# Setup phase rewritten: high butterfly stages as block-diagonal matmuls through DRAM regrouping, prepared in step with the first block's front half

A Trainium2 kernel in Tile, reviewed for correctness before it was run.

## The reference

~~~python
import numpy as np
import jax
import jax.numpy as jnp
def _softmax(x, axis=-1):
    return jax.nn.softmax(x, axis=axis)
def _gelu(x):
    return jax.nn.gelu(x, approximate=True)
def _silu(x):
    return jax.nn.silu(x)
def _sigmoid(x):
    return jax.nn.sigmoid(x)
def _layernorm(x, axis=-1, eps=1e-05):
    m = jnp.mean(x, axis=axis, keepdims=True)
    v = jnp.var(x, axis=axis, keepdims=True)
    return (x - m) / jnp.sqrt(v + eps)
def _scatter_add(tgt, idx, src, axis=0):
    return tgt.at[idx].add(src)
def _segment_sum(src, seg, n):
    return jax.ops.segment_sum(src, seg, n)
kernel_name = 'mk_decoder_preln_d1_seqx_r2_3ebc81'
def setup_inputs(seed: int=0):
    np.random.seed(seed)
    _w = jnp.asarray
    def _rec_inputs():
        import jax
        import jax.numpy as jnp
        _rk = jax.random.key(seed)
        x = -0.0002928 + 1 * jax.random.normal(jax.random.fold_in(_rk, 1), (4, 2048, 512), jnp.float32)
        _lenS = 2048 - jax.random.randint(jax.random.fold_in(_rk, 7), (4,), 0, max(1, 2048 // 4) + 1, jnp.int32)
        _lenS2 = 77 - jax.random.randint(jax.random.fold_in(_rk, 8), (4,), 0, max(1, 77 // 4) + 1, jnp.int32)
        _ctx_1024P = jax.random.normal(jax.random.fold_in(_rk, 11), (4, 16, 512), jnp.float32)
        _ctx_1024c = jax.random.dirichlet(jax.random.fold_in(_rk, 511), 0.3 * jnp.ones((16,), jnp.float32), (4, 77))
        _ctx_1024t = jnp.einsum('bsk,bkd->bsd', _ctx_1024c, _ctx_1024P)
        _ctx_1024t = _ctx_1024t * jax.lax.rsqrt(jnp.mean(jnp.square(_ctx_1024t)) + 1e-12) * 0.953939
        ctx_1024 = 4.13588e-05 + 0.999923 * (_ctx_1024t + 0.3 * jax.random.normal(jax.random.fold_in(_rk, 611), (4, 77, 512), jnp.float32))
        return (x, ctx_1024)
    x, ctx_1024 = _rec_inputs()
    def _L0_attn_setup():
        import math
        import jax, jax.numpy as jnp
        import numpy as np
        from numpy.linalg import eigh
        H_STATE = 64
        N_FEAT = 512
        P_BLOCKS = N_FEAT // H_STATE
        DT_MIN, DT_MAX = (0.001, 0.1)
        def make_DPLR_HiPPO(N):
            Pv = np.sqrt(1 + 2 * np.arange(N))
            A = Pv[:, None] * Pv[None, :]
            A = -(np.tril(A) - np.diag(np.arange(N)))
            Plr = np.sqrt(np.arange(N) + 0.5)
            S = A + Plr[:, None] * Plr[None, :]
            S_diag = np.diagonal(S)
            Lambda_real = np.mean(S_diag) * np.ones_like(S_diag)
            Lambda_imag, V = eigh(S * -1j)
            return (Lambda_real + 1j * Lambda_imag, V)
        key = jax.random.key(seed)
        k_x, k_dt = jax.random.split(key)
        T, B = (1024, 8)
        xs = jax.random.normal(k_x, (T, B, N_FEAT), dtype=jnp.float32)
        Lambda, V = make_DPLR_HiPPO(H_STATE)
        log_Lambda_real = jnp.log(-jnp.asarray(Lambda.real, dtype=jnp.float32))
        Lambda_imag = jnp.asarray(Lambda.imag, dtype=jnp.float32)
        V = jnp.asarray(V, dtype=jnp.complex64)
        Vinv = jnp.conj(V).T
        log_dt = jax.random.uniform(k_dt, (H_STATE,), dtype=jnp.float32) * (math.log(DT_MAX) - math.log(DT_MIN) + math.log(DT_MIN))
        return {'xs': xs, 'log_dt': log_dt, 'log_Lambda_real': log_Lambda_real, 'Lambda_imag': Lambda_imag, 'V': V, 'Vinv': Vinv}
    _L0_attn_all = _L0_attn_setup()
    _L0_attn_in = {k: v for k, v in _L0_attn_all.items() if k in ('log_dt', 'log_Lambda_real', 'Lambda_imag', 'V', 'Vinv')}
    del _L0_attn_all
    def _L0_xattn_setup():
        import jax, jax.numpy as jnp
        import numpy as np
        D_MODEL = 512
        N_HEADS = 16
        D_HEAD = D_MODEL // N_HEADS
        key = jax.random.key(seed)
        ks = jax.random.split(key, 6)
        query = jax.random.normal(ks[0], (2, 1024, D_MODEL), dtype=jnp.float32)
        context = jax.random.normal(ks[1], (2, 2048, D_MODEL), dtype=jnp.float32)
        s = 1.0 / np.sqrt(D_MODEL)
        Wq = jax.random.normal(ks[2], (D_MODEL, D_MODEL), dtype=jnp.float32) * s
        Wk = jax.random.normal(ks[3], (D_MODEL, D_MODEL), dtype=jnp.float32) * s
        Wv = jax.random.normal(ks[4], (D_MODEL, D_MODEL), dtype=jnp.float32) * s
        Wo = jax.random.normal(ks[5], (D_MODEL, D_MODEL), dtype=jnp.float32) * s
        return {'query': query, 'context': context, 'Wq': Wq, 'Wk': Wk, 'Wv': Wv, 'Wo': Wo}
    _L0_xattn_all = _L0_xattn_setup()
    _L0_xattn_in = {k: v for k, v in _L0_xattn_all.items() if k in ('Wq', 'Wk', 'Wv', 'Wo')}
    del _L0_xattn_all
    def _L0_ffn_setup():
        import jax, jax.numpy as jnp
        import numpy as np
        D_MODEL = 512
        EXPANSION = 4
        D_HIDDEN = D_MODEL * EXPANSION
        NUM_STAGES = int(np.log2(D_HIDDEN))
        def butterfly(y, weights, dim):
            lead = y.shape[:-1]
            for stage in range(weights.shape[0]):
                s = 2 ** stage
                nb = dim // (2 * s)
                yr = y.reshape(*lead, nb, 2, s)
                a = yr[..., 0, :]
                b = yr[..., 1, :]
                w = weights[stage].reshape(nb, s, 2, 2)
                na = w[..., 0, 0] * a + w[..., 0, 1] * b
                nb2 = w[..., 1, 0] * a + w[..., 1, 1] * b
                y = jnp.stack([na, nb2], axis=-2).reshape(*lead, dim)
            return y
        key = jax.random.key(seed)
        ks = jax.random.split(key, 6)
        B, S = (4, 1024)
        x = jax.random.normal(ks[0], (B, S, D_MODEL), jnp.float32)
        W_exp = jax.random.normal(ks[1], (D_MODEL, D_HIDDEN), jnp.float32) * 0.02
        b_exp = jnp.zeros((D_HIDDEN,), jnp.float32)
        up_weights = jax.random.normal(ks[2], (NUM_STAGES, D_HIDDEN // 2, 2, 2), jnp.float32) * 0.02
        up_bias = jnp.zeros((D_HIDDEN,), jnp.float32)
        down_weights = jax.random.normal(ks[3], (NUM_STAGES, D_HIDDEN // 2, 2, 2), jnp.float32) * 0.02
        W_con = jax.random.normal(ks[4], (D_HIDDEN, D_MODEL), jnp.float32) * 0.02
        b_con = jnp.zeros((D_MODEL,), jnp.float32)
        down_bias = jnp.zeros((D_MODEL,), jnp.float32)
        return dict(x=x, W_exp=W_exp, b_exp=b_exp, up_weights=up_weights, up_bias=up_bias, down_weights=down_weights, W_con=W_con, b_con=b_con, down_bias=down_bias)
    _L0_ffn_all = _L0_ffn_setup()
    _L0_ffn_in = {k: v for k, v in _L0_ffn_all.items() if k in ('W_exp', 'b_exp', 'up_weights', 'up_bias', 'down_weights', 'W_con', 'b_con', 'down_bias')}
    del _L0_ffn_all
    return {'x': x, 'ctx_1024': ctx_1024, 'L0_attn_log_dt': _L0_attn_in['log_dt'], 'L0_attn_log_Lambda_real': _L0_attn_in['log_Lambda_real'], 'L0_attn_Lambda_imag': _L0_attn_in['Lambda_imag'], 'L0_attn_V': _L0_attn_in['V'], 'L0_attn_Vinv': _L0_attn_in['Vinv'], 'L0_xattn_Wq': _L0_xattn_in['Wq'], 'L0_xattn_Wk': _L0_xattn_in['Wk'], 'L0_xattn_Wv': _L0_xattn_in['Wv'], 'L0_xattn_Wo': _L0_xattn_in['Wo'], 'L0_ffn_W_exp': _L0_ffn_in['W_exp'], 'L0_ffn_b_exp': _L0_ffn_in['b_exp'], 'L0_ffn_up_weights': _L0_ffn_in['up_weights'], 'L0_ffn_up_bias': _L0_ffn_in['up_bias'], 'L0_ffn_down_weights': _L0_ffn_in['down_weights'], 'L0_ffn_W_con': _L0_ffn_in['W_con'], 'L0_ffn_b_con': _L0_ffn_in['b_con'], 'L0_ffn_down_bias': _L0_ffn_in['down_bias']}
def reference(x, ctx_1024, L0_attn_log_dt, L0_attn_log_Lambda_real, L0_attn_Lambda_imag, L0_attn_V, L0_attn_Vinv, L0_xattn_Wq, L0_xattn_Wk, L0_xattn_Wv, L0_xattn_Wo, L0_ffn_W_exp, L0_ffn_b_exp, L0_ffn_up_weights, L0_ffn_up_bias, L0_ffn_down_weights, L0_ffn_W_con, L0_ffn_b_con, L0_ffn_down_bias):
    import jax
    import jax.numpy as jnp
    def _L0_attn_ref(xs, log_dt, log_Lambda_real, Lambda_imag, V, Vinv):
        import math
        import jax, jax.numpy as jnp
        import numpy as np
        from numpy.linalg import eigh
        H_STATE = 64
        N_FEAT = 512
        P_BLOCKS = N_FEAT // H_STATE
        DT_MIN, DT_MAX = (0.001, 0.1)
        def make_DPLR_HiPPO(N):
            Pv = np.sqrt(1 + 2 * np.arange(N))
            A = Pv[:, None] * Pv[None, :]
            A = -(np.tril(A) - np.diag(np.arange(N)))
            Plr = np.sqrt(np.arange(N) + 0.5)
            S = A + Plr[:, None] * Plr[None, :]
            S_diag = np.diagonal(S)
            Lambda_real = np.mean(S_diag) * np.ones_like(S_diag)
            Lambda_imag, V = eigh(S * -1j)
            return (Lambda_real + 1j * Lambda_imag, V)
        T, B = (xs.shape[0], xs.shape[1])
        shape = xs.shape
        x = xs.reshape(T, B, P_BLOCKS, H_STATE).astype(jnp.complex64)
        dt = jnp.exp(log_dt)
        Lambda_real = -jnp.exp(log_Lambda_real)
        A = jnp.exp((Lambda_real + 1j * Lambda_imag) * dt)
        Vinv_dt = Vinv * dt[:, None]
        u = jnp.einsum('hk,tbpk->tbph', Vinv_dt, x)
        def step(z, u_t):
            y = A * z + u_t
            z_new = jnp.einsum('hk,bpk->bph', V, y)
            return (z_new, z_new)
        z0 = jnp.zeros((B, P_BLOCKS, H_STATE), dtype=jnp.complex64)
        _, ys = jax.lax.scan(step, z0, u)
        return 2.0 * ys.real.reshape(shape)
    def _L0_xattn_ref(query, context, Wq, Wk, Wv, Wo):
        import jax, jax.numpy as jnp
        import numpy as np
        D_MODEL = 512
        N_HEADS = 16
        D_HEAD = D_MODEL // N_HEADS
        B, T_q, D = query.shape
        T_c = context.shape[1]
        Q = (query @ Wq.T).reshape(B, T_q, N_HEADS, D_HEAD)
        K = (context @ Wk.T).reshape(B, T_c, N_HEADS, D_HEAD)
        V = (context @ Wv.T).reshape(B, T_c, N_HEADS, D_HEAD)
        scale = jnp.sqrt(jnp.asarray(D_HEAD, dtype=query.dtype))
        scores = jnp.einsum('bqhd,bkhd->bhqk', Q, K) / scale
        attn = jax.nn.softmax(scores, axis=-1)
        out = jnp.einsum('bhqk,bkhd->bqhd', attn, V).reshape(B, T_q, D)
        return out @ Wo.T
    def _L0_ffn_ref(x, W_exp, b_exp, up_weights, up_bias, down_weights, W_con, b_con, down_bias):
        import jax, jax.numpy as jnp
        import numpy as np
        D_MODEL = 512
        EXPANSION = 4
        D_HIDDEN = D_MODEL * EXPANSION
        NUM_STAGES = int(np.log2(D_HIDDEN))
        def butterfly(y, weights, dim):
            lead = y.shape[:-1]
            for stage in range(weights.shape[0]):
                s = 2 ** stage
                nb = dim // (2 * s)
                yr = y.reshape(*lead, nb, 2, s)
                a = yr[..., 0, :]
                b = yr[..., 1, :]
                w = weights[stage].reshape(nb, s, 2, 2)
                na = w[..., 0, 0] * a + w[..., 0, 1] * b
                nb2 = w[..., 1, 0] * a + w[..., 1, 1] * b
                y = jnp.stack([na, nb2], axis=-2).reshape(*lead, dim)
            return y
        h = jnp.einsum('bsd,dh->bsh', x, W_exp) + b_exp
        h = butterfly(h, up_weights, D_HIDDEN)
        h = jax.nn.gelu(h + up_bias, approximate=False)
        h = butterfly(h, down_weights, D_HIDDEN)
        y = jnp.einsum('bsh,hd->bsd', h, W_con) + b_con
        return y + down_bias
    x = x + _L0_attn_ref(_layernorm(x, axis=-1), L0_attn_log_dt, L0_attn_log_Lambda_real, L0_attn_Lambda_imag, L0_attn_V, L0_attn_Vinv)
    x = x + _L0_xattn_ref(_layernorm(x, axis=-1), ctx_1024, L0_xattn_Wq, L0_xattn_Wk, L0_xattn_Wv, L0_xattn_Wo)
    x = x + _L0_ffn_ref(_layernorm(x, axis=-1), L0_ffn_W_exp, L0_ffn_b_exp, L0_ffn_up_weights, L0_ffn_up_bias, L0_ffn_down_weights, L0_ffn_W_con, L0_ffn_b_con, L0_ffn_down_bias)
    return x
_drawn_inputs = setup_inputs
def setup_inputs(seed=0):
    import zlib
    import numpy as np
    out = dict(_drawn_inputs(seed))
    spreads = {'L0_attn_log_Lambda_real': (-0.6931471824645996, 0.6),
     'L0_ffn_b_exp': (0.0, 0.1),
     'L0_ffn_up_bias': (0.0, 0.1),
     'L0_ffn_b_con': (0.0, 0.1),
     'L0_ffn_down_bias': (0.0, 0.1)}
    factors = {}
    for name, (base, spread) in spreads.items():
        noise = np.random.default_rng([zlib.crc32(name.encode()), seed]).standard_normal(out[name].shape)
        drawn = base * np.exp(spread * noise) if base else spread * noise
        out[name] = jnp.asarray(drawn.astype(out[name].dtype))
    for name, factor in factors.items():
        out[name] = (out[name] * factor).astype(out[name].dtype)
    return out
~~~

## The kernel before

This version passed the check below.

~~~python
import math
from contextlib import ExitStack
import numpy as np
import concourse.bass as bass
import concourse.tile as tile
from concourse import mybir
from concourse.masks import make_identity
from concourse._compat import with_exitstack
F32 = mybir.dt.float32
I32 = mybir.dt.int32
AF = mybir.ActivationFunctionType
ALU = mybir.AluOpType
AX = mybir.AxisListType
P = 128
T, B, D = 4, 2048, 512
NS = 64
NK, NH, DH = 77, 16, 32
HID = 2048
NC = D // P
NB = HID // P
NU = B // P
HC = D + 1
LOW = 7
HIGH = 4
LN_EPS = 1e-5
MAGIC = 12582912.0
def _f32(v):
    return float(np.float32(v))
def _split(v, bits, n):
    out = []
    for _ in range(n - 1):
        m, e = math.frexp(v)
        s = math.ldexp(math.trunc(m * 2.0 ** bits), e - bits)
        out.append(s)
        v -= s
    return out + [_f32(v)]
def _exp(nc, pool, out, x, n):
    k = pool.tile([NS, n], F32, tag=f"exp_k{n}", name="exp_k")
    r = pool.tile([NS, n], F32, tag=f"exp_r{n}", name="exp_r")
    p = pool.tile([NS, n], F32, tag=f"exp_p{n}", name="exp_p")
    ki = pool.tile([NS, n], I32, tag=f"exp_i{n}", name="exp_i")
    nc.vector.tensor_scalar(k, x, 1.0 / math.log(2.0), MAGIC, ALU.mult, ALU.add)
    nc.vector.tensor_scalar(k, k, -MAGIC, None, ALU.add)
    nc.vector.tensor_scalar(k, k, -126.0, 127.0, ALU.max, ALU.min)
    hi, lo = _split(math.log(2.0), 12, 2)
    nc.vector.scalar_tensor_tensor(r, k, -hi, x, ALU.mult, ALU.add)
    nc.vector.scalar_tensor_tensor(r, k, -lo, r, ALU.mult, ALU.add)
    nc.vector.tensor_scalar(p, r, 1.0 / math.factorial(8), None, ALU.mult)
    for i in range(7, 0, -1):
        nc.vector.scalar_tensor_tensor(p, p, 1.0 / math.factorial(i), r, ALU.add, ALU.mult)
    nc.vector.tensor_scalar(k, k, 127.0, 8388608.0, ALU.add, ALU.mult)
    nc.vector.tensor_copy(ki, k)
    nc.vector.scalar_tensor_tensor(out, p, 1.0, ki.bitcast(F32), ALU.add, ALU.mult)
def _recurrence_taps(nc, pool, psum, ssm_vec, ssm_vt, ssm_vinv, gt):
    vec = pool.tile([NS, 3], F32, name="vec")
    vt = pool.tile([NS, 3, NS], F32, name="vt")
    pz = pool.tile([NS, 2, 2 * NS], F32, tag="pz", bufs=2, name="pz")
    nc.sync.dma_start(out=vec, in_=ssm_vec)
    nc.sync.dma_start(out=vt[:, 0:2, :], in_=ssm_vt)
    nc.sync.dma_start(out=pz, in_=ssm_vinv)
    e = pool.tile([NS, 2], F32, name="e")
    _exp(nc, pool, e, vec[:, 0:2], 2)
    dt = e[:, 0:1]
    th = pool.tile([NS, 2], F32, name="th")
    nc.vector.tensor_tensor(th[:, 0:1], e[:, 1:2], dt, ALU.mult)
    nc.vector.tensor_scalar(th[:, 0:1], th[:, 0:1], -1.0, None, ALU.mult)
    nc.vector.tensor_tensor(th[:, 1:2], vec[:, 2:3], dt, ALU.mult)
    mag = pool.tile([NS, 1], F32, name="mag")
    _exp(nc, pool, mag, th[:, 0:1], 1)
    k = pool.tile([NS, 1], F32, name="k")
    r = pool.tile([NS, 2], F32, name="r")
    nc.vector.tensor_scalar(k, th[:, 1:2], 0.5 / math.pi, MAGIC, ALU.mult, ALU.add)
    nc.vector.tensor_scalar(k, k, -MAGIC, None, ALU.add)
    prev = th[:, 1:2]
    for c in _split(2.0 * math.pi, 8, 5):
        nc.vector.scalar_tensor_tensor(r[:, 0:1], k, -c, prev, ALU.mult, ALU.add)
        prev = r[:, 0:1]
    nc.vector.tensor_scalar(r[:, 0:1], r[:, 0:1], -3.1415925, 3.1415925, ALU.max, ALU.min)
    nc.vector.tensor_scalar(r[:, 1:2], r[:, 0:1], 0.5, None, ALU.mult)
    sn = pool.tile([NS, 2], F32, name="sn")
    nc.scalar.activation(sn, r, AF.Sin)
    az = pool.tile([NS, 2], F32, name="az")
    nc.vector.tensor_tensor(az[:, 0:1], sn[:, 1:2], sn[:, 1:2], ALU.mult)
    nc.vector.tensor_scalar(az[:, 0:1], az[:, 0:1], -2.0, 1.0, ALU.mult, ALU.add)
    nc.vector.tensor_tensor(az[:, 0:1], az[:, 0:1], mag, ALU.mult)
    nc.vector.tensor_tensor(az[:, 1:2], sn[:, 0:1], mag, ALU.mult)
    nc.vector.tensor_scalar(vt[:, 2, :], vt[:, 1, :], -1.0, None, ALU.mult)
    nc.vector.tensor_scalar(pz, pz, dt, None, ALU.mult)
    nc.gpsimd.memset(gt, 0.0)
    for j in range(T):
        ps = psum.tile([P, 512], F32, tag="f", name="ps_g")
        nc.tensor.matmul(ps[:, 0:NS], lhsT=pz[:, 0, :], rhs=vt[:, 0, :], start=True, stop=False)
        nc.tensor.matmul(ps[:, 0:NS], lhsT=pz[:, 1, :], rhs=vt[:, 2, :], start=False, stop=True)
        for h in range(2):
            q = slice(h * NS, (h + 1) * NS)
            nc.vector.tensor_scalar(gt[q, j, q], ps[q, 0:NS], 2.0, None, ALU.mult)
        if j == T - 1:
            break
        rr = psum.tile([P, 512], F32, tag="f", name="ps_rr")[0:NS, 0 : 2 * NS]
        ri = psum.tile([P, 512], F32, tag="f", name="ps_ri")[0:NS, 0 : 2 * NS]
        nc.tensor.matmul(rr, lhsT=vt[:, 0, :], rhs=pz[:, 0, :], start=True, stop=False)
        nc.tensor.matmul(rr, lhsT=vt[:, 2, :], rhs=pz[:, 1, :], start=False, stop=True)
        nc.tensor.matmul(ri, lhsT=vt[:, 0, :], rhs=pz[:, 1, :], start=True, stop=False)
        nc.tensor.matmul(ri, lhsT=vt[:, 1, :], rhs=pz[:, 0, :], start=False, stop=True)
        nxt = pool.tile([NS, 2, 2 * NS], F32, tag="pz", bufs=2, name="pz_next")
        ti = pool.tile([NS, 2, 2 * NS], F32, tag="ti", name="ti")
        nc.vector.tensor_scalar(ti[:, 0, :], ri, az[:, 1:2], None, ALU.mult)
        nc.vector.scalar_tensor_tensor(nxt[:, 0, :], rr, az[:, 0:1], ti[:, 0, :], ALU.mult, ALU.subtract)
        nc.vector.tensor_scalar(ti[:, 1, :], rr, az[:, 1:2], None, ALU.mult)
        nc.vector.scalar_tensor_tensor(nxt[:, 1, :], ri, az[:, 0:1], ti[:, 1, :], ALU.mult, ALU.add)
        pz = nxt
def _keys_values(nc, pool, psum, ctx_t, wk_t, wv_t, kbd, vsb):
    ct = pool.tile([P, NC, T * NK], F32, name="ct")
    wk = pool.tile([P, NC, D], F32, name="wk")
    wv = pool.tile([P, NC, D], F32, name="wv")
    nc.sync.dma_start(out=ct, in_=ctx_t.rearrange("(c p) k -> p c k", p=P))
    nc.sync.dma_start(out=wk, in_=wk_t.rearrange("(c p) e -> p c e", p=P))
    nc.sync.dma_start(out=wv, in_=wv_t.rearrange("(c p) e -> p c e", p=P))
    nc.gpsimd.memset(kbd, 0.0)
    for g in range(NC):
        ps = psum.tile([P, 512], F32, tag="h", name="ps_k")
        for c in range(NC):
            nc.tensor.matmul(ps[:, 0 : T * NK], lhsT=wk[:, c, g * P : (g + 1) * P], rhs=ct[:, c, :],
                             start=c == 0, stop=c == NC - 1)
        for j in range(4):
            q = slice(j * DH, (j + 1) * DH)
            nc.vector.tensor_copy(kbd[q, :, g, j * NK : (j + 1) * NK],
                                  ps[q, 0 : T * NK].rearrange("p (b k) -> p b k", b=T))
    for b in range(T):
        ps = psum.tile([P, 512], F32, tag="h", name="ps_v")
        for c in range(NC):
            nc.tensor.matmul(ps[0:NK, :], lhsT=ct[:, c, b * NK : (b + 1) * NK], rhs=wv[:, c, :],
                             start=c == 0, stop=c == NC - 1)
        nc.scalar.copy(vsb[:, b, :], ps[0:NK, :])
def _cross_stage(nc, pool, w, coef, q, transposed, cols):
    s = 2 ** q
    for hi in range(NB // (2 * s)):
        for lo in range(s):
            a, b, pi = hi * 2 * s + lo, hi * 2 * s + s + lo, hi * s + lo
            ab, ba = (2, 1) if transposed else (1, 2)
            ca, cb = coef[:, q, pi, 0:1], coef[:, q, pi, ab : ab + 1]
            da, db = coef[:, q, pi, ba : ba + 1], coef[:, q, pi, 3:4]
            ta = pool.tile([P, HC], F32, tag="ta", bufs=2, name="ta")
            tb = pool.tile([P, HC], F32, tag="tb", bufs=2, name="tb")
            nc.scalar.activation(ta[:, 0:cols], w[:, a, :], AF.Copy, scale=ca)
            nc.scalar.activation(tb[:, 0:cols], w[:, a, :], AF.Copy, scale=da)
            nc.vector.scalar_tensor_tensor(w[:, a, :], w[:, b, :], cb, ta[:, 0:cols], ALU.mult, ALU.add)
            nc.vector.scalar_tensor_tensor(w[:, b, :], w[:, b, :], db, tb[:, 0:cols], ALU.mult, ALU.add)
def _low_products(nc, low, transposed):
    e, off = low[:, 0 : 2 * NB], 2 * NB
    for s in range(1, LOW):
        n = 2 ** s
        w = low[:, off : off + NB * 2 * n]
        off += NB * 2 * n
        if transposed:
            v, old = w.rearrange("p (x c) -> p x c", c=2), e.unsqueeze(2).to_broadcast([P, NB * n, 2])
        else:
            v = w.rearrange("p (b r x) -> p b r x", b=NB, r=2)
            old = e.rearrange("p (b x) -> p b x", b=NB).unsqueeze(2).to_broadcast([P, NB, 2, n])
        nc.gpsimd.tensor_tensor(v, v, old, ALU.mult)
        e = w
    return e.rearrange("p (b x) -> p b x", b=NB)
def _up_weights(nc, pool, psum, ident, wexp_t, up_low, up_high, up_bias, wup, bias):
    t = pool.tile([P, NB, HC], F32, tag="t", name="t_up")
    low = pool.tile([P, NB * 2 * (P - 1)], F32, tag="lowc", name="low_up")
    high = pool.tile([P, HIGH, NB // 2, 4], F32, tag="highc", bufs=2, name="high_up")
    ub = pool.tile([P, NB], F32, name="ub")
    nc.sync.dma_start(out=low, in_=up_low)
    nc.sync.dma_start(out=high, in_=up_high)
    nc.sync.dma_start(out=ub, in_=up_bias)
    src = wexp_t.rearrange("(b p) d -> p b d", p=P)
    for i in range(4):
        nc.sync.dma_start(out=t[:, 4 * i : 4 * i + 4, :], in_=src[:, 4 * i : 4 * i + 4, :])
    e = _low_products(nc, low, False)
    for b in range(NB):
        ps = psum.tile([P, 512], F32, tag="h", name="ps_z")
        pb = psum.tile([P, 512], F32, tag="f", name="ps_zb")
        nc.tensor.matmul(ps, lhsT=e[:, b, :], rhs=t[:, b, 0:D], start=True, stop=True)
        nc.tensor.matmul(pb[:, 0:1], lhsT=e[:, b, :], rhs=t[:, b, D:HC], start=True, stop=True)
        nc.scalar.copy(t[:, b, 0:D], ps)
        nc.vector.tensor_copy(t[:, b, D:HC], pb[:, 0:1])
    for q in range(HIGH):
        _cross_stage(nc, pool, t, high, q, False, HC)
    for b in range(NB):
        ps = psum.tile([P, NC, P], F32, tag="h", name="ps_ut")
        for c in range(NC):
            nc.tensor.transpose(ps[:, c, :], t[:, b, c * P : (c + 1) * P], ident)
        nc.vector.tensor_copy(wup[:, :, b * P : (b + 1) * P], ps)
    nc.vector.tensor_tensor(bias, t[:, :, D], ub, ALU.add)
def _down_weights(nc, pool, psum, wcon, dn_low, dn_high, wdn):
    low = pool.tile([P, NB * 2 * (P - 1)], F32, tag="lowc", name="low_dn")
    high = pool.tile([P, HIGH, NB // 2, 4], F32, tag="highc", bufs=2, name="high_dn")
    nc.sync.dma_start(out=high, in_=dn_high)
    src = wcon.rearrange("(b p) d -> p b d", p=P)
    for i in range(4):
        nc.sync.dma_start(out=wdn[:, 4 * i : 4 * i + 4, :], in_=src[:, 4 * i : 4 * i + 4, :])
    nc.sync.dma_start(out=low, in_=dn_low)
    e = _low_products(nc, low, True)
    for q in range(HIGH - 1, -1, -1):
        _cross_stage(nc, pool, wdn, high, q, True, D)
    for b in range(NB):
        ps = psum.tile([P, 512], F32, tag="h", name="ps_d")
        nc.tensor.matmul(ps, lhsT=e[:, b, :], rhs=wdn[:, b, :], start=True, stop=True)
        nc.scalar.copy(wdn[:, b, :], ps)
@with_exitstack
def kernel_body(ctx: ExitStack, tc: tile.TileContext, x, ctx_t, ssm_vec, ssm_vt, ssm_vinv, wq_t, wk_t, wv_t,
                        wo_t, wexp_t, up_low, up_high, up_bias, dn_low, dn_high, wcon, b_con, down_bias, out):
    nc = tc.nc
    const = ctx.enter_context(tc.tile_pool(name="const", bufs=1))
    xpool = ctx.enter_context(tc.tile_pool(name="x", bufs=3))
    psum = ctx.enter_context(tc.tile_pool(name="psum", bufs=2, space=bass.MemoryType.PSUM))
    psum_y = ctx.enter_context(tc.tile_pool(name="psum_y", bufs=1, space=bass.MemoryType.PSUM))
    ident = const.tile([P, P], F32, name="ident")
    gt = const.tile([P, T, P], F32, name="gt")
    kbd = const.tile([P, T, NC, 4 * NK], F32, name="kbd")
    vsb = const.tile([NK, T, D], F32, name="vsb")
    wq = const.tile([P, NC, D], F32, name="wq")
    wo = const.tile([P, NC, D], F32, name="wo")
    wup = const.tile([P, NC, HID], F32, name="wup")
    wdn = const.tile([P, NB, D], F32, name="wdn")
    hbias = const.tile([P, NB], F32, name="hbias")
    ybias = const.tile([P, D], F32, name="ybias")
    make_identity(nc, ident)
    def load_x(u):
        xt = xpool.tile([P, T, D], F32, tag="xt", name=f"xt{u}")
        nc.sync.dma_start(out=xt, in_=x[:, u * P : (u + 1) * P, :].rearrange("t p d -> p t d"))
        return xt
    with tc.tile_pool(name="prep1", bufs=1) as pool:
        _recurrence_taps(nc, pool, psum, ssm_vec, ssm_vt, ssm_vinv, gt)
        _keys_values(nc, pool, psum, ctx_t, wk_t, wv_t, kbd, vsb)
    with tc.tile_pool(name="prep2", bufs=1) as pool:
        _up_weights(nc, pool, psum, ident, wexp_t, up_low, up_high, up_bias, wup, hbias)
        _down_weights(nc, pool, psum, wcon, dn_low, dn_high, wdn)
        db = pool.tile([P, D], F32, name="db")
        nc.sync.dma_start(out=ybias, in_=b_con.partition_broadcast(P))
        nc.sync.dma_start(out=db, in_=down_bias.partition_broadcast(P))
        nc.gpsimd.tensor_tensor(ybias, ybias, db, ALU.add)
    nc.sync.dma_start(out=wq, in_=wq_t.rearrange("(c p) e -> p c e", p=P))
    nc.sync.dma_start(out=wo, in_=wo_t.rearrange("(c p) e -> p c e", p=P))
    work = ctx.enter_context(tc.tile_pool(name="work", bufs=2))
    small = ctx.enter_context(tc.tile_pool(name="small", bufs=2))
    def norm_stats(xt):
        st = small.tile([P, T, 6], F32, tag="st", name="st")
        mv = small.tile([P, T, 2], F32, tag="mv", name="mv")
        for t in range(T):
            nc.vector.bn_stats(st[:, t, :], xt[:, t, :])
            nc.vector.bn_aggr(mv[:, t, :], st[:, t, :])
        v = small.tile([P, T], F32, tag="v", name="v")
        vi = small.tile([P, T], I32, tag="vi", name="vi")
        y = small.tile([P, T], F32, tag="y", name="y")
        w = small.tile([P, T], F32, tag="w", name="w")
        nc.vector.tensor_scalar(v, mv[:, :, 1], LN_EPS, None, ALU.add)
        nc.vector.tensor_scalar(vi, v.bitcast(I32), 1, None, ALU.logical_shift_right)
        nc.vector.tensor_scalar(y.bitcast(I32), vi, -1.0, 1597463007.0, ALU.mult, ALU.add)
        nc.vector.tensor_scalar(v, v, -0.5, None, ALU.mult)
        for _ in range(3):
            nc.vector.tensor_tensor(w, y, v, ALU.mult)
            nc.vector.tensor_tensor(w, w, y, ALU.mult)
            nc.vector.scalar_tensor_tensor(y, w, 1.5, y, ALU.add, ALU.mult)
        return mv, y
    def norm_step(xt, mv, y, t, xnt):
        xn = work.tile([P, D], F32, tag="xn", name="xn")
        nc.vector.tensor_scalar(xn, xt[:, t, :], mv[:, t, 0:1], y[:, t : t + 1], ALU.subtract, ALU.mult)
        ps = psum.tile([P, NC, P], F32, tag="f", name="ps_t")
        for c in range(NC):
            nc.tensor.transpose(ps[:, c, :], xn[:, c * P : (c + 1) * P], ident)
        nc.scalar.copy(xnt[:, :, t, :], ps)
    def normed(xt, res):
        mv, y = norm_stats(xt)
        xnt = work.tile([P, NC, T, P], F32, tag="xnt", bufs=2, name="xnt")
        for t in range(T):
            norm_step(xt, mv, y, t, xnt)
            yield
        res.append(xnt)
    def front(u, xt, res):
        got = []
        yield from normed(xt, got)
        xnt = got.pop()
        for c in range(NC):
            ps = psum.tile([P, T, P], F32, tag="f", name="ps_s")
            for s in range(T):
                nc.tensor.matmul(ps[:, s:T, :], lhsT=xnt[:, c, s, :], rhs=gt[:, 0 : T - s, :],
                                 start=s == 0, stop=s == T - 1)
            xc = xt[:, :, c * P : (c + 1) * P]
            nc.vector.tensor_tensor(xc, ps, xc, ALU.add)
            yield
        yield from normed(xt, got)
        xnt = got.pop()
        qt = work.tile([P, NC, T, P], F32, tag="qt", bufs=1, name="qt")
        for g in range(NC):
            ps = psum.tile([P, T, P], F32, tag="f", name="ps_q")
            for c in range(NC):
                nc.tensor.matmul(ps, lhsT=wq[:, c, g * P : (g + 1) * P], rhs=xnt[:, c, :, :],
                                 start=c == 0, stop=c == NC - 1)
            nc.scalar.copy(qt[:, g, :, :], ps)
            yield
        probs = [None] * T
        for t in range(T + 1):
            if t < T:
                pr = work.tile([P, NH, NK], F32, tag="pr", name="pr")
                for g in range(NC):
                    ps = psum.tile([P, 512], F32, tag="f", name="ps_sc")
                    nc.tensor.matmul(ps[:, 0 : 4 * NK], lhsT=qt[:, g, t, :], rhs=kbd[:, t, g, :], start=True, stop=True)
                    sc = ps[:, 0 : 4 * NK].rearrange("p (j k) -> p j k", j=4)
                    mx = small.tile([P, 4], F32, tag="mx", bufs=4, name="mx")
                    pg = pr[:, 4 * g : 4 * g + 4, :]
                    nc.vector.tensor_reduce(mx, sc, AX.X, ALU.max)
                    nc.vector.tensor_tensor(pg, sc, mx.unsqueeze(2).to_broadcast([P, 4, NK]), ALU.subtract)
                    nc.scalar.activation(pg, pg, AF.Exp, scale=1.0 / math.sqrt(DH))
                sm = small.tile([P, NH], F32, tag="sm", name="sm")
                nc.vector.tensor_reduce(sm, pr, AX.X, ALU.add)
                nc.vector.reciprocal(sm, sm)
                nc.gpsimd.tensor_tensor(pr, pr, sm.unsqueeze(2).to_broadcast([P, NH, NK]), ALU.mult)
                probs[t] = pr
                yield
            if t == 0:
                continue
            pr, tt = probs[t - 1], t - 1
            po = psum.tile([P, NC, P], F32, tag="f", name="ps_o")
            for g in range(NC):
                pt_ps = psum.tile([P, 4, P], F32, tag="f", name="ps_pt")
                for j in range(4):
                    nc.tensor.transpose(pt_ps[0:NK, j, :], pr[:, 4 * g + j, :], ident)
                pt = work.tile([NK, 4, P], F32, tag="pt", bufs=3, name="pt")
                if g % 2:
                    nc.scalar.copy(pt, pt_ps[0:NK])
                else:
                    nc.vector.tensor_copy(pt, pt_ps[0:NK])
                for j in range(4):
                    h = 4 * g + j
                    nc.tensor.matmul(po[j * DH : (j + 1) * DH, g, :], lhsT=vsb[:, tt, h * DH : (h + 1) * DH],
                                     rhs=pt[:, j, :], start=True, stop=True, tile_position=(0, j * DH))
            ot = work.tile([P, NC, P], F32, tag="ot", name="ot")
            nc.vector.tensor_copy(ot, po)
            yield
            ps = psum.tile([P, D], F32, tag="f", name="ps_w")
            for g in range(NC):
                nc.tensor.matmul(ps, lhsT=ot[:, g, :], rhs=wo[:, g, :], start=g == 0, stop=g == NC - 1)
            nc.vector.tensor_tensor(xt[:, tt, :], ps, xt[:, tt, :], ALU.add)
            yield
        yield from normed(xt, got)
        nc.gpsimd.tensor_tensor(xt, xt, ybias.unsqueeze(1).to_broadcast([P, T, D]), ALU.add)
        res.append((u, xt, got.pop()))
    def feed_forward(u, xt, xnt, other):
        acc = [psum_y.tile([P, D], F32, tag=f"y{t}", name=f"ps_y{t}") for t in range(T)]
        def down(b, ht):
            for t in range(T):
                nc.tensor.matmul(acc[t], lhsT=ht[:, t, :], rhs=wdn[:, b, :], start=b == 0, stop=b == NB - 1)
        ht = None
        for b in range(NB):
            ps = psum.tile([P, T, P], F32, tag="h", name="ps_h")
            for c in range(NC):
                nc.tensor.matmul(ps, lhsT=wup[:, c, b * P : (b + 1) * P], rhs=xnt[:, c, :, :],
                                 start=c == 0, stop=c == NC - 1)
            if ht is not None:
                down(b - 1, ht)
            ht = work.tile([P, T, P], F32, tag="ht", bufs=3, name="ht")
            nc.scalar.activation(ht, ps, AF.Gelu, bias=hbias[:, b : b + 1])
            for _ in range(2):
                next(other, None)
        down(NB - 1, ht)
        for t in range(T):
            yo = work.tile([P, D], F32, tag="yo", name="yo")
            nc.vector.tensor_tensor(yo, acc[t], xt[:, t, :], ALU.add)
            nc.sync.dma_start(out=out[t, u * P : (u + 1) * P, :], in_=yo)
        for _ in other:
            pass
    xts = {u: load_x(u) for u in range(2)}
    ready = []
    for _ in front(0, xts.pop(0), ready):
        pass
    for u in range(NU):
        if u + 2 < NU:
            xts[u + 2] = load_x(u + 2)
        other = front(u + 1, xts.pop(u + 1), ready) if u + 1 < NU else iter(())
        feed_forward(*ready.pop(0), other)
def _low_coefs(w, transposed):
    part = np.arange(P)
    out = []
    order = range(LOW - 1, -1, -1) if transposed else range(LOW)
    for s in order:
        n = 2 ** s
        ws = w[s].reshape(NB, P // (2 * n), n, 2, 2)
        bit = (part >> s) & 1
        if transposed:
            got = ws[:, :, part & (n - 1)]
            got = got[:, :, part, bit]
            got = got.transpose(2, 0, 1, 3)
        else:
            got = ws[:, part >> (s + 1)]
            got = got.transpose(1, 4, 0, 3, 2)[part, bit]
        out.append(got.reshape(P, -1))
    return np.ascontiguousarray(np.concatenate(out, axis=1))
def _high_coefs(w):
    return np.ascontiguousarray(w[LOW:].reshape(HIGH, NB // 2, P, 4).transpose(2, 0, 1, 3))
def _layout(i):
    i = {k: np.asarray(v) for k, v in i.items()}
    v = np.ascontiguousarray(i["L0_attn_V"]).view(np.float32).reshape(NS, NS, 2)
    vinv = np.ascontiguousarray(i["L0_attn_Vinv"]).view(np.float32).reshape(NS, NS, 2).transpose(0, 2, 1)
    up, dn = i["L0_ffn_up_weights"], i["L0_ffn_down_weights"]
    arrays = {
        "x": i["x"],
        "ctx_t": i["ctx_1024"].transpose(2, 0, 1).reshape(D, T * NK),
        "ssm_vec": np.stack([i["L0_attn_log_dt"], i["L0_attn_log_Lambda_real"], i["L0_attn_Lambda_imag"]], axis=1),
        "ssm_vt": v.transpose(1, 2, 0),
        "ssm_vinv": np.concatenate([vinv, vinv], axis=2),
        "wq_t": i["L0_xattn_Wq"].T,
        "wk_t": i["L0_xattn_Wk"].T,
        "wv_t": i["L0_xattn_Wv"].T,
        "wo_t": i["L0_xattn_Wo"].T,
        "wexp_t": np.concatenate([i["L0_ffn_W_exp"].T, i["L0_ffn_b_exp"][:, None]], axis=1),
        "up_low": _low_coefs(up, False),
        "up_high": _high_coefs(up),
        "up_bias": i["L0_ffn_up_bias"].reshape(NB, P).T,
        "dn_low": _low_coefs(dn, True),
        "dn_high": _high_coefs(dn),
        "wcon": i["L0_ffn_W_con"],
        "b_con": i["L0_ffn_b_con"],
        "down_bias": i["L0_ffn_down_bias"],
    }
    return {k: np.ascontiguousarray(a) for k, a in arrays.items()}
def kernel(**inputs):
    import concourse.bacc as _bacc
    from concourse.bass_utils import run_bass_kernel_spmd as _run
    nc = _bacc.Bacc("TRN2", target_bir_lowering=False, num_devices=1)
    arrays, args = {}, []
    for name, a in _layout(inputs).items():
        arrays[f"in_{name}"] = a
        args.append(nc.dram_tensor(f"in_{name}", a.shape, mybir.dt.from_np(a.dtype), kind="ExternalInput").ap())
    args.append(nc.dram_tensor("out_0", (T, B, D), F32, kind="ExternalOutput").ap())
    with tile.TileContext(nc) as tc:
        kernel_body(tc, *args)
    r = _run(nc, [arrays], core_ids=[0])
    return r.results[0]["out_0"]
~~~

## The change

The change replaces the elementwise cross-block butterfly stages of the FFN weights with matmuls. The four high stages are multiplied into one 16×16 matrix per low index, regrouped through DRAM so that partition p holds hidden rows 16p..16p+15, and applied as block-diagonal 128×128 operands. The up product lands directly in transposed form in `wup`. Preparation becomes a generator that runs alongside `front(0)`, uses the idle accumulator banks as extra PSUM buffers, and borrows `wup` and `wdn` as scratch so that everything fits in SBUF.

~~~diff
--- before.py
+++ after.py
@@ -108,12 +108,12 @@
         nc.vector.scalar_tensor_tensor(nxt[:, 0, :], rr, az[:, 0:1], ti[:, 0, :], ALU.mult, ALU.subtract)
         nc.vector.tensor_scalar(ti[:, 1, :], rr, az[:, 1:2], None, ALU.mult)
         nc.vector.scalar_tensor_tensor(nxt[:, 1, :], ri, az[:, 0:1], ti[:, 1, :], ALU.mult, ALU.add)
         pz = nxt
-def _keys_values(nc, pool, psum, ctx_t, wk_t, wv_t, kbd, vsb):
-    ct = pool.tile([P, NC, T * NK], F32, name="ct")
-    wk = pool.tile([P, NC, D], F32, name="wk")
-    wv = pool.tile([P, NC, D], F32, name="wv")
+def _keys_values(nc, psum, ctx_t, wk_t, wv_t, kbd, vsb, room):
+    wk = room[:, 0, :].rearrange("p (c e) -> p c e", c=NC)
+    wv = room[:, 1, :].rearrange("p (c e) -> p c e", c=NC)
+    ct = room[:, 2, 0 : NC * T * NK].rearrange("p (c k) -> p c k", c=NC)
     nc.sync.dma_start(out=ct, in_=ctx_t.rearrange("(c p) k -> p c k", p=P))
     nc.sync.dma_start(out=wk, in_=wk_t.rearrange("(c p) e -> p c e", p=P))
     nc.sync.dma_start(out=wv, in_=wv_t.rearrange("(c p) e -> p c e", p=P))
     nc.gpsimd.memset(kbd, 0.0)
@@ -131,22 +131,8 @@
         for c in range(NC):
             nc.tensor.matmul(ps[0:NK, :], lhsT=ct[:, c, b * NK : (b + 1) * NK], rhs=wv[:, c, :],
                              start=c == 0, stop=c == NC - 1)
         nc.scalar.copy(vsb[:, b, :], ps[0:NK, :])
-def _cross_stage(nc, pool, w, coef, q, transposed, cols):
-    s = 2 ** q
-    for hi in range(NB // (2 * s)):
-        for lo in range(s):
-            a, b, pi = hi * 2 * s + lo, hi * 2 * s + s + lo, hi * s + lo
-            ab, ba = (2, 1) if transposed else (1, 2)
-            ca, cb = coef[:, q, pi, 0:1], coef[:, q, pi, ab : ab + 1]
-            da, db = coef[:, q, pi, ba : ba + 1], coef[:, q, pi, 3:4]
-            ta = pool.tile([P, HC], F32, tag="ta", bufs=2, name="ta")
-            tb = pool.tile([P, HC], F32, tag="tb", bufs=2, name="tb")
-            nc.scalar.activation(ta[:, 0:cols], w[:, a, :], AF.Copy, scale=ca)
-            nc.scalar.activation(tb[:, 0:cols], w[:, a, :], AF.Copy, scale=da)
-            nc.vector.scalar_tensor_tensor(w[:, a, :], w[:, b, :], cb, ta[:, 0:cols], ALU.mult, ALU.add)
-            nc.vector.scalar_tensor_tensor(w[:, b, :], w[:, b, :], db, tb[:, 0:cols], ALU.mult, ALU.add)
 def _low_products(nc, low, transposed):
     e, off = low[:, 0 : 2 * NB], 2 * NB
     for s in range(1, LOW):
         n = 2 ** s
@@ -159,56 +145,137 @@
             old = e.rearrange("p (b x) -> p b x", b=NB).unsqueeze(2).to_broadcast([P, NB, 2, n])
         nc.gpsimd.tensor_tensor(v, v, old, ALU.mult)
         e = w
     return e.rearrange("p (b x) -> p b x", b=NB)
-def _up_weights(nc, pool, psum, ident, wexp_t, up_low, up_high, up_bias, wup, bias):
-    t = pool.tile([P, NB, HC], F32, tag="t", name="t_up")
+def _high_products(nc, pool, high, by_end):
+    e = None
+    for q in range(HIGH):
+        n = 2 ** q
+        h = NB // (2 * n)
+        new = pool.tile([P, NB, 2 * n], F32, tag=f"hp{q}", name=f"hp{q}")
+        if by_end and q == HIGH - 1:
+            v = new.rearrange("p (t l) (h f g) -> p h f g t l", h=h, f=2, t=2)
+        else:
+            v = new.rearrange("p (h f g) (t l) -> p h f g t l", h=h, f=2, t=2)
+        for f in range(2):
+            for to in range(2):
+                c = high[:, q, :, 2 * to + f].rearrange("p (h l) -> p h l", h=h)
+                if q == 0:
+                    nc.gpsimd.tensor_copy(v[:, :, f, 0, to, :], c)
+                    continue
+                old = e.rearrange("p (h f g) l -> p h f g l", h=h, f=2)
+                for i in range(h):
+                    nc.gpsimd.tensor_tensor(v[:, i, f, :, to, :], old[:, i, f],
+                                            c[:, i, :].unsqueeze(1).to_broadcast([P, n, n]), ALU.mult)
+        e = new
+    return e
+def _regrouped(nc, pool, scratch, e, name):
+    nc.sync.dma_start(out=scratch.rearrange("(b j) k -> j b k", j=P), in_=e)
+    out = pool.tile([P, NB, NB], F32, tag="hp", bufs=2, name=name)
+    nc.sync.dma_start(out=out, in_=scratch.rearrange("(p m) k -> p m k", m=NB))
+    return out
+def _prepare(nc, pool, banks, dram, ident, wexp_t, up_low, up_high, up_bias, dn_low, dn_high, wcon, wup, wdn, bias):
+    sub = P // NB
+    rows = dram.tile([HID, D], F32, name="rows_up")
+    rows_dn = dram.tile([HID, D], F32, name="rows_dn")
+    brow = dram.tile([2, HID], F32, name="brow")
+    hscr = [dram.tile([HID, NB], F32, name=f"hscr{i}") for i in range(2)]
+    t = wdn
+    mask = pool.tile([P, sub], F32, name="mask")
+    nc.vector.tensor_reduce(mask, ident.rearrange("p (b i) -> p i b", i=sub), AX.X, ALU.add)
+    def evict(i, out, ps):
+        if i % 2:
+            nc.scalar.copy(out, ps)
+        else:
+            nc.vector.tensor_copy(out, ps)
+    def diagonal(hp, m):
+        bd = pool.tile([P, NB, sub], F32, tag="bd", bufs=3, name="bd")
+        nc.gpsimd.tensor_tensor(bd, hp[:, m, :].unsqueeze(2).to_broadcast([P, NB, sub]),
+                                mask.unsqueeze(1).to_broadcast([P, NB, sub]), ALU.mult)
+        return bd.rearrange("p b i -> p (b i)")
     low = pool.tile([P, NB * 2 * (P - 1)], F32, tag="lowc", name="low_up")
     high = pool.tile([P, HIGH, NB // 2, 4], F32, tag="highc", bufs=2, name="high_up")
     ub = pool.tile([P, NB], F32, name="ub")
+    b1 = pool.tile([P, NB], F32, name="b1")
+    b2 = pool.tile([P, NB], F32, name="b2")
     nc.sync.dma_start(out=low, in_=up_low)
     nc.sync.dma_start(out=high, in_=up_high)
     nc.sync.dma_start(out=ub, in_=up_bias)
     src = wexp_t.rearrange("(b p) d -> p b d", p=P)
+    nc.sync.dma_start(out=b1, in_=src[:, :, D])
+    for i in range(4):
+        nc.sync.dma_start(out=t[:, 4 * i : 4 * i + 4, :], in_=src[:, 4 * i : 4 * i + 4, 0:D])
+    yield
+    e = _low_products(nc, low, False)
+    hp = _regrouped(nc, pool, hscr[0], _high_products(nc, pool, high, False), "hp_up")
+    yield
+    pb = banks()
+    for b in range(NB):
+        ps = banks()
+        nc.tensor.matmul(ps, lhsT=e[:, b, :], rhs=t[:, b, :], start=True, stop=True)
+        nc.tensor.matmul(pb[:, b : b + 1], lhsT=e[:, b, :], rhs=b1[:, b : b + 1], start=True, stop=True)
+        evict(b, t[:, b, :], ps)
+        nc.sync.dma_start(out=rows[b * P : (b + 1) * P, :], in_=t[:, b, :])
+        if b % 4 == 3:
+            yield
+    nc.vector.tensor_copy(b1, pb[:, 0:NB])
+    nc.sync.dma_start(out=brow[0, :].rearrange("(b p) -> p b", p=P), in_=b1)
+    nc.sync.dma_start(out=b2, in_=brow[0, :].rearrange("(p m) -> p m", m=NB))
+    back = rows.rearrange("(p m) d -> p m d", m=NB)
+    for i in range(4):
+        nc.sync.dma_start(out=t[:, 4 * i : 4 * i + 4, :], in_=back[:, 4 * i : 4 * i + 4, :])
+    high = pool.tile([P, HIGH, NB // 2, 4], F32, tag="highc", bufs=2, name="high_dn")
+    nc.sync.dma_start(out=high, in_=dn_high)
+    yield
+    hp_dn = _regrouped(nc, pool, hscr[1], _high_products(nc, pool, high, True), "hp_dn")
+    low = pool.tile([P, NB * 2 * (P - 1)], F32, tag="lowc", name="low_dn")
+    nc.sync.dma_start(out=low, in_=dn_low)
+    e = _low_products(nc, low, True)
+    yield
+    pb = banks()
+    for m in range(NB):
+        bd = diagonal(hp, m)
+        ps = banks().rearrange("p (c k) -> p c k", c=NC)
+        for c in range(NC):
+            nc.tensor.matmul(ps[:, c, :], lhsT=t[:, m, c * P : (c + 1) * P], rhs=bd, start=True, stop=True)
+        nc.tensor.matmul(pb[:, m : m + 1], lhsT=bd, rhs=b2[:, m : m + 1], start=True, stop=True)
+        evict(m, wup.rearrange("p c (k m) -> p m c k", m=NB)[:, m], ps)
+        if m % 4 == 3:
+            yield
+    nc.vector.tensor_copy(b2, pb[:, 0:NB])
+    nc.sync.dma_start(out=brow[1, :].rearrange("(p m) -> p m", m=NB), in_=b2)
+    nc.sync.dma_start(out=b1, in_=brow[1, :].rearrange("(b p) -> p b", p=P))
+    nc.vector.tensor_tensor(bias, b1, ub, ALU.add)
+    src = wcon.rearrange("(p m) d -> p m d", m=NB)
     for i in range(4):
         nc.sync.dma_start(out=t[:, 4 * i : 4 * i + 4, :], in_=src[:, 4 * i : 4 * i + 4, :])
-    e = _low_products(nc, low, False)
+    yield
+    for m in range(NB):
+        ps = banks()
+        nc.tensor.matmul(ps, lhsT=diagonal(hp_dn, m), rhs=t[:, m, :], start=True, stop=True)
+        evict(m, t[:, m, :], ps)
+        nc.sync.dma_start(out=rows_dn.rearrange("(p m) d -> p m d", m=NB)[:, m, :], in_=t[:, m, :])
+        if m % 4 == 3:
+            yield
+    src = rows_dn.rearrange("(b p) d -> p b d", p=P)
+    for i in range(4):
+        nc.sync.dma_start(out=t[:, 4 * i : 4 * i + 4, :], in_=src[:, 4 * i : 4 * i + 4, :])
+    yield
     for b in range(NB):
-        ps = psum.tile([P, 512], F32, tag="h", name="ps_z")
-        pb = psum.tile([P, 512], F32, tag="f", name="ps_zb")
-        nc.tensor.matmul(ps, lhsT=e[:, b, :], rhs=t[:, b, 0:D], start=True, stop=True)
-        nc.tensor.matmul(pb[:, 0:1], lhsT=e[:, b, :], rhs=t[:, b, D:HC], start=True, stop=True)
-        nc.scalar.copy(t[:, b, 0:D], ps)
-        nc.vector.tensor_copy(t[:, b, D:HC], pb[:, 0:1])
-    for q in range(HIGH):
-        _cross_stage(nc, pool, t, high, q, False, HC)
-    for b in range(NB):
-        ps = psum.tile([P, NC, P], F32, tag="h", name="ps_ut")
-        for c in range(NC):
-            nc.tensor.transpose(ps[:, c, :], t[:, b, c * P : (c + 1) * P], ident)
-        nc.vector.tensor_copy(wup[:, :, b * P : (b + 1) * P], ps)
-    nc.vector.tensor_tensor(bias, t[:, :, D], ub, ALU.add)
-def _down_weights(nc, pool, psum, wcon, dn_low, dn_high, wdn):
-    low = pool.tile([P, NB * 2 * (P - 1)], F32, tag="lowc", name="low_dn")
-    high = pool.tile([P, HIGH, NB // 2, 4], F32, tag="highc", bufs=2, name="high_dn")
-    nc.sync.dma_start(out=high, in_=dn_high)
-    src = wcon.rearrange("(b p) d -> p b d", p=P)
-    for i in range(4):
-        nc.sync.dma_start(out=wdn[:, 4 * i : 4 * i + 4, :], in_=src[:, 4 * i : 4 * i + 4, :])
-    nc.sync.dma_start(out=low, in_=dn_low)
-    e = _low_products(nc, low, True)
-    for q in range(HIGH - 1, -1, -1):
-        _cross_stage(nc, pool, wdn, high, q, True, D)
-    for b in range(NB):
-        ps = psum.tile([P, 512], F32, tag="h", name="ps_d")
-        nc.tensor.matmul(ps, lhsT=e[:, b, :], rhs=wdn[:, b, :], start=True, stop=True)
-        nc.scalar.copy(wdn[:, b, :], ps)
+        ps = banks()
+        nc.tensor.matmul(ps, lhsT=e[:, b, :], rhs=t[:, b, :], start=True, stop=True)
+        evict(b, wdn[:, b, :], ps)
+        if b % 4 == 3:
+            yield
 @with_exitstack
 def kernel_body(ctx: ExitStack, tc: tile.TileContext, x, ctx_t, ssm_vec, ssm_vt, ssm_vinv, wq_t, wk_t, wv_t,
                         wo_t, wexp_t, up_low, up_high, up_bias, dn_low, dn_high, wcon, b_con, down_bias, out):
     nc = tc.nc
     const = ctx.enter_context(tc.tile_pool(name="const", bufs=1))
-    xpool = ctx.enter_context(tc.tile_pool(name="x", bufs=3))
+    xpool = ctx.enter_context(tc.tile_pool(name="x", bufs=2))
+    work = ctx.enter_context(tc.tile_pool(name="work", bufs=2))
+    small = ctx.enter_context(tc.tile_pool(name="small", bufs=2))
+    dram = ctx.enter_context(tc.tile_pool(name="dram", bufs=1, space=bass.MemoryType.DRAM))
     psum = ctx.enter_context(tc.tile_pool(name="psum", bufs=2, space=bass.MemoryType.PSUM))
     psum_y = ctx.enter_context(tc.tile_pool(name="psum_y", bufs=1, space=bass.MemoryType.PSUM))
     ident = const.tile([P, P], F32, name="ident")
     gt = const.tile([P, T, P], F32, name="gt")
@@ -224,22 +291,8 @@
     def load_x(u):
         xt = xpool.tile([P, T, D], F32, tag="xt", name=f"xt{u}")
         nc.sync.dma_start(out=xt, in_=x[:, u * P : (u + 1) * P, :].rearrange("t p d -> p t d"))
         return xt
-    with tc.tile_pool(name="prep1", bufs=1) as pool:
-        _recurrence_taps(nc, pool, psum, ssm_vec, ssm_vt, ssm_vinv, gt)
-        _keys_values(nc, pool, psum, ctx_t, wk_t, wv_t, kbd, vsb)
-    with tc.tile_pool(name="prep2", bufs=1) as pool:
-        _up_weights(nc, pool, psum, ident, wexp_t, up_low, up_high, up_bias, wup, hbias)
-        _down_weights(nc, pool, psum, wcon, dn_low, dn_high, wdn)
-        db = pool.tile([P, D], F32, name="db")
-        nc.sync.dma_start(out=ybias, in_=b_con.partition_broadcast(P))
-        nc.sync.dma_start(out=db, in_=down_bias.partition_broadcast(P))
-        nc.gpsimd.tensor_tensor(ybias, ybias, db, ALU.add)
-    nc.sync.dma_start(out=wq, in_=wq_t.rearrange("(c p) e -> p c e", p=P))
-    nc.sync.dma_start(out=wo, in_=wo_t.rearrange("(c p) e -> p c e", p=P))
-    work = ctx.enter_context(tc.tile_pool(name="work", bufs=2))
-    small = ctx.enter_context(tc.tile_pool(name="small", bufs=2))
     def norm_stats(xt):
         st = small.tile([P, T, 6], F32, tag="st", name="st")
         mv = small.tile([P, T, 2], F32, tag="mv", name="mv")
         for t in range(T):
@@ -353,28 +406,51 @@
                 nc.tensor.matmul(ps, lhsT=wup[:, c, b * P : (b + 1) * P], rhs=xnt[:, c, :, :],
                                  start=c == 0, stop=c == NC - 1)
             if ht is not None:
                 down(b - 1, ht)
-            ht = work.tile([P, T, P], F32, tag="ht", bufs=3, name="ht")
+            ht = ffn.tile([P, T, P], F32, tag="ht", bufs=3, name="ht")
             nc.scalar.activation(ht, ps, AF.Gelu, bias=hbias[:, b : b + 1])
             for _ in range(2):
                 next(other, None)
         down(NB - 1, ht)
         for t in range(T):
-            yo = work.tile([P, D], F32, tag="yo", name="yo")
+            yo = ffn.tile([P, D], F32, tag="yo", name="yo")
             nc.vector.tensor_tensor(yo, acc[t], xt[:, t, :], ALU.add)
             nc.sync.dma_start(out=out[t, u * P : (u + 1) * P, :], in_=yo)
         for _ in other:
             pass
-    xts = {u: load_x(u) for u in range(2)}
+    turn = [0]
+    def banks():
+        turn[0] = (turn[0] + 1) % (T + 2)
+        if turn[0] < T:
+            return psum_y.tile([P, D], F32, tag=f"y{turn[0]}", name="ps_p")
+        return psum.tile([P, D], F32, tag="h", name="ps_p")
+    xts = {0: load_x(0)}
     ready = []
-    for _ in front(0, xts.pop(0), ready):
-        pass
+    with tc.tile_pool(name="prep", bufs=1) as pool:
+        _recurrence_taps(nc, pool, psum, ssm_vec, ssm_vt, ssm_vinv, gt)
+        prep = _prepare(nc, pool, banks, dram, ident, wexp_t, up_low, up_high, up_bias, dn_low, dn_high, wcon,
+                        wup, wdn, hbias)
+        next(prep)
+        _keys_values(nc, psum, ctx_t, wk_t, wv_t, kbd, vsb, wup)
+        nc.sync.dma_start(out=wq, in_=wq_t.rearrange("(c p) e -> p c e", p=P))
+        nc.sync.dma_start(out=wo, in_=wo_t.rearrange("(c p) e -> p c e", p=P))
+        db = pool.tile([P, D], F32, name="db")
+        nc.sync.dma_start(out=ybias, in_=b_con.partition_broadcast(P))
+        nc.sync.dma_start(out=db, in_=down_bias.partition_broadcast(P))
+        nc.gpsimd.tensor_tensor(ybias, ybias, db, ALU.add)
+        xts[1] = load_x(1)
+        first = front(0, xts.pop(0), ready)
+        for _ in prep:
+            next(first, None)
+        for _ in first:
+            pass
+    ffn = ctx.enter_context(tc.tile_pool(name="ffn", bufs=2))
     for u in range(NU):
+        other = front(u + 1, xts.pop(u + 1), ready) if u + 1 < NU else iter(())
+        feed_forward(*ready.pop(0), other)
         if u + 2 < NU:
             xts[u + 2] = load_x(u + 2)
-        other = front(u + 1, xts.pop(u + 1), ready) if u + 1 < NU else iter(())
-        feed_forward(*ready.pop(0), other)
 def _low_coefs(w, transposed):
     part = np.arange(P)
     out = []
     order = range(LOW - 1, -1, -1) if transposed else range(LOW)
~~~

## The check

The check is the build for the chip, then a run in the instruction-level simulator with its race detector on. The run must end, and the outputs must be finite and agree with the reference within bounds. The ways it can end:

A. it passes
B. a data race: two accesses to the same memory (SBUF, PSUM or DRAM) that nothing orders, a PSUM bank conflict among them
C. a semaphore race: a wait that different increments can meet, or an increment or clear that is not ordered with a wait and can change what the wait sees
D. deadlock or hang: instructions wait on each other for ever, whether the build finds the cycle, the simulator stops, or the run times out
E. NaN or inf turns up in an output or on the way
F. wrong values: finite, but they differ from the reference by more than the check allows
G. a read of memory that was never written or still holds another tile's data, or an access out of bounds
H. the build refuses the kernel: no space, an operand or instruction that the hardware rules do not allow, or a check of the builder such as low-precision accumulation
I. the chip stops the program with an error

## The review, before the run

**PSUM slots, the riskiest area.** There are eight banks: `f`×2, `h`×2, and `y0`..`y3` with `bufs=1`. `banks()` cycles y1, y2, y3, h, h, y0. `_prepare` takes `pb = banks()` from this cycle and keeps it across a 16-trip loop that calls `banks()` every trip.

*Up low loop.* `pb` is y1, and trips 0..4 take y2, y3, h, h, y0. Trip 5 asks for y1 again, and trip 11 does too. `pb` is freed only after `tensor_copy(b1, pb[:, 0:NB])`, which needs the bias matmuls of trips 5..15. In program order this is a cycle. It opens only if those matmuls run ahead of the blocked `ps`. They read just `e[:, b, :]` and `b1`, so a reordering scheduler can do that.

*Up high loop.* `pb` is now y0, and trips 5 and 11 ask for y0. Here each bias matmul also needs `bd = diagonal(hp, m)`, from a tag with `bufs=3`.
- bd(5) stays held because its four `ps` matmuls wait for y0.
- If slots rotate, bd(8) waits for bd(5), which waits for `pb`, which waits for bias matmul 8. That is a closed cycle.
- If any free slot may serve, bd(5) and bd(11) hold two slots, and trips 12..15 must pass through the third.
- That passage also needs later evictions to overtake eviction 5. They write `wup.rearrange("p c (k m) -> p m c k", m=NB)[:, m]`, which interleaves at a step of 16 elements.
- If the dependency tracker treats interleaved writes as overlapping, evictions 6..15 queue behind eviction 5. Then ps(12) cannot get y1, bd(5), bd(11) and bd(12) fill all three slots, and bd(13) never starts.

The loop therefore builds only with reordering, any-slot reuse and exact strided overlap together. A `pb` outside the rotation would need none of these.

**SBUF space.** In bytes per partition: const 114496, x 16384, work 48768, small about 768, prep about 29400. The total is about 209.8 thousand against about 212,800 (about 208 KiB). It fits by about 3 KB, assuming padding to 32 bytes. `ffn` opens after `prep` closes and needs only 10240.

**Algebra, safe.** `_high_products` builds E[from, to] as the product of w_q[from>>(q+1), to low bits][to_q, from_q], which matches `pi = hi*s + lo`. `by_end` swaps to [to, from], the lhsT that the transposed down side needs. Regrouping gives i = 16p+m, so block = p//8 and the mask is p%8. `bd` columns b'·8+i agree, and `wup` column k·16+m is the right hidden index. Low and high order matches the old code on both sides.

**Scratch reuse, safe.** `wk`, `wv` and `ct` fit in three 2048-wide rows of `wup` (ct uses 1232). Their matmul reads precede the evictions by tracked dependencies. `t = wdn` is reloaded after its stores and matmuls, again on tracked tiles. Every column of `wup` and `wdn` is rewritten before the FFN reads it.

**DRAM tiles, safe.** `rows`, `rows_dn`, `brow` and `hscr` are pool tiles, each (for `brow`, each row) fully written before being read, and their order is tracked.

**PSUM written-bits, safe.** Several `start=True` matmuls share a bank in disjoint columns and nothing accumulates. The Trainium skill's "PSUM — Partial Sum Buffer" says such a start clears bits and leaves data.

**x buffers, safe.** With two slots, `load_x(u+2)` now follows `feed_forward(u)`, the last reader of xt(u).

**DMA shapes.** `src[:, :, D]` and the `"(b p) -> p b"` views move single 4-byte elements. They are slow but legal, about 2048 elements each; a builder check on contiguity is a small risk.

**Numerics.** Products of 0.02-scale weights stay well inside fp32 range.

The least trusted place is `pb = banks()` in the loop over `diagonal(hp, m)`.

Chances: A 0.33, B 0.02, C 0.01, D 0.50, E 0.01, F 0.02, G 0.02, H 0.08, I 0.01.

Forecast: D

## The result

The version passed the check. It also gave the right result on a Trainium2 chip.

## Why

**The PSUM bank held across the loop.** The places at risk are the two lines `pb = banks()`, because `banks()` goes on handing out the same tags while `pb` is live. Before the low loop `turn` is 0, so `pb` is y1 and trips 0 to 4 take y2, y3, h, h, y0. Trips 5 and 11 ask for y1 again.

In code order `pb` comes first, written from trip 0 on, and the trip-5 `ps` comes later. The later tile therefore waits for the earlier one. `pb` is released only after `nc.vector.tensor_copy(b1, pb[:, 0:NB])`, which needs the bias matmuls of trips 5 to 15.

Those matmuls stand after the blocked write in the code, but they read only `e[:, b, :]` and `b1[:, b : b + 1]`. They are ready, and Tile may move ready work ahead. The release is reached and no cycle forms.

**The high loop.** After 17 calls `turn` is 5, so `pb` is now y0, and trips 5 and 11 ask for y0. Each bias matmul also needs its own `bd`, from `tag="bd", bufs=3`.

The `bd` of trip 5 stays in use until its four blocked `ps` matmuls run, and so does that of trip 11. Two of the three slots are then held. Trips 6 to 10 pass through the free slots, and trips 12 to 15 pass through the one that remains.

This works only if any free slot of a tag may serve. By count, rotation would make the `bd` of trip 8 wait for that of trip 5 and close the cycle.

The passage also needs trip 12 to get y1. The earlier holder is the `ps` of trip 6, so its eviction must finish while the eviction of trip 5 is still waiting. Both write `wup.rearrange("p c (k m) -> p m c k", m=NB)[:, m]`, which is element c·2048 + 16k + m. Different m never share an element, so no data dependency joins them.

The build passed, so by this count Tile did not chain these writes. That is an inference; no schedule is shown.

**The small slip.** With `bufs=2` on `bd`, trips 5 and 11 would hold both slots. The `bd` of trip 12 would never be written, and `pb` would never be released. By count that is a deadlock (not run).

**Scratch reuse.** `_keys_values` places `wk`, `wv` and `ct` inside `wup`; `ct` takes 1232 of 2048 columns. Its matmuls read before the evictions of the high loop write, on the same tracked tile. `t = wdn` is stored, reloaded and consumed in turn. The DRAM tiles `rows`, `rows_dn` and `hscr`, and each row of `brow`, are written whole before they are read back. The race detector reported nothing.

**PSUM bits.** `pb` takes 16 single-column matmuls with `start=True`, and none accumulates. The Trainium skill's "PSUM — Partial Sum Buffer" says that such a start clears status bits in the bank and leaves the data, so columns already written survive.

**Indices.** The regrouping puts row 16p+m on partition p, so the block number is p//8 and `mask` selects p%8. The column b'·8+i of `bd` then stands for hidden row 16·(b'·8+i)+m, which the strided `wup` view stores in its place. On the down side `by_end` exchanges the two indices.

**x tiles.** `bufs=2` is enough because `load_x(u + 2)` now comes after `feed_forward`, the last reader of the slot.

**Not settled.** The result does not show which order Tile chose, nor how close the high loop came to having no slot left.

## On a chip

A simulator pass does not by itself rule out PSUM collisions on silicon: the skill page on PSUM says that the hardware neither arbitrates nor stalls when two engines meet in one bank and quadrant. For this version the question is answered for the run made, since it gave the right result on a Trainium2 chip; nothing shown speaks of its speed there.

## The review in hindsight

The forecast was D and the version passed. The review counted the tags and slots correctly and named the exact conditions under which the loop builds: reordering, any-slot reuse and disjoint strided writes. It then took the conjunction as unlikely instead of closing the conditions that reading could close.

Too much weight was put on "If the dependency tracker treats interleaved writes as overlapping, evictions 6..15 queue behind eviction 5." The consequence follows by count, but nothing shown supported its premise of a false dependency. The view puts trip m at elements c·2048 + 16k + m, so no two trips share an element, and a true dependency was excluded by reading.

"If slots rotate" was a supposition of the same kind: Tile allocates slots from a free pool, and ready work may be reordered. The code does not show how exact Tile's overlap test is on strided views, so that doubt was fair. The even weight it gave to a deadlock was not.

Its checks of space, algebra, scratch reuse and x slots all held.

## What to carry to other kernels

When a tile stays live across a loop that takes more tiles of the same tag, list the trips that block, count the operand slots they hold, and check that at least one slot remains for the later trips that lead to the release. In this kernel two blocked trips and `bufs=3` left exactly one. Before calling such a loop a deadlock, ask whether the work that leads to the release depends on the blocked trips through real shared elements; interleaved writes that share none did not stop this build.
